# A change to a kernel

A Trainium2 kernel in raw Bass. Each change is traced through the code before it is run; then its result is given, and at the end why.

## The inputs

From the reference program:

~~~python
kernel_name = 'mk_early_fusion_d1_tok_img512_r4_66f2b7'
~~~

The reference program's inputs, by name, type and shape:

~~~text
x: float32 [32, 128, 50, 3]
txt: float32 [32, 128, 128]
L0_tok_W0: float32 [3, 64]
L0_tok_as0: float32 [4, 16]
L0_tok_ad0: float32 [4, 16]
L0_tok_bg0: float32 [64]
L0_tok_R0: float32 [3, 64]
L0_tok_g0: float32 [64]
L0_tok_b0: float32 [64]
L0_tok_W1: float32 [64, 128]
L0_tok_as1: float32 [4, 32]
L0_tok_ad1: float32 [4, 32]
L0_tok_bg1: float32 [128]
L0_tok_R1: float32 [64, 128]
L0_tok_g1: float32 [128]
L0_tok_b1: float32 [128]
L0_tok_W2: float32 [128, 64]
L0_tok_as2: float32 [4, 16]
L0_tok_ad2: float32 [4, 16]
L0_tok_bg2: float32 [64]
L0_tok_R2: float32 [128, 64]
L0_tok_g2: float32 [64]
L0_tok_b2: float32 [64]
L0_tok_fpW: float32 [3200, 128]
L0_tok_fpb: float32 [128]
L0_tok_fng: float32 [128]
L0_tok_fnb: float32 [128]
L0_tok_edge_index: int32 [2, 148]
L0_attn_w_k1: float32 [128, 128]
L0_attn_w_k2: float32 [128, 128]
L0_attn_w_v1: float32 [128, 128]
L0_attn_w_v2: float32 [128, 128]
L0_attn_w_q1: float32 [128, 128]
L0_attn_w_q2: float32 [128, 128]
L0_attn_conv_k_w: float32 [128, 1, 4]
L0_attn_conv_k_b: float32 [128]
L0_attn_conv_v_w: float32 [128, 1, 4]
L0_attn_conv_v_b: float32 [128]
L0_attn_conv_q_w: float32 [128, 1, 4]
L0_attn_conv_q_b: float32 [128]
L0_attn_gate_d_w: float32 [128, 128]
L0_attn_gate_d_b: float32 [128]
L0_attn_gate_lr_w: float32 [128, 128]
L0_attn_gate_lr_b: float32 [128]
L0_attn_gate_m_w: float32 [128, 128]
L0_attn_gate_m_b: float32 [128]
L0_attn_w_out: float32 [128, 128]
L0_attn_mem_w1: float32 [256, 128]
L0_attn_mem_w2: float32 [128, 256]
L0_attn_mom1: float32 [256, 128]
L0_attn_mom2: float32 [128, 256]
L0_ffn_router_w: float32 [8, 128]
L0_ffn_w1: float32 [8, 512, 128]
L0_ffn_b1: float32 [8, 512]
L0_ffn_w2: float32 [8, 128, 512]
L0_ffn_b2: float32 [8, 128]
~~~

## The kernel

This version passes the check below. Parts that the changes do not touch are left out, as marked.

~~~python
import numpy as np
import concourse.bass as bass
from concourse import mybir
from contextlib import ExitStack
G, J, DIN = 4096, 50, 3
HEADS = 4
F0, F1, F2 = 64, 128, 64
P = 128
GH = 2
STEPS = G // (P * GH)
J_EDGES = 2 * (J - 1) + J
CJ = 4
NCH = (J + CJ - 1) // CJ
NCOL = CJ * P
JP = NCH * CJ
JS = 10
AR = 3 * JS * HEADS
NT = [NCH, GH * NCH, NCH]
T0 = [0, NCH, 3 * NCH]
TASKS = 4 * NCH
AGG = TASKS - NCH
TOK = GH * 2 * P
E, FF = 8, 512
MT = FF // P
HID = 256
GROUPS1, GROUPS2 = (J + 1) * 7, (J + 1) * 4
GROUPS = GROUPS1 + GROUPS2
VR = GH * NCH
SR = 8 * NCH
C1S = (NCH + 1) // 2
SR1 = C1S * GH * 8
RR = 3 * VR
NEG = -3.0e38
EPS = 1e-5
def joints(c):
    return min(CJ, J - CJ * c)
def task(l, n):
    return (n // GH, n % GH) if l == 1 else (n, None)
def build(nc, A, out):
    fp32, bf16, i32, u32 = mybir.dt.float32, mybir.dt.bfloat16, mybir.dt.int32, mybir.dt.uint32
    ALU, ACT = mybir.AluOpType, mybir.ActivationFunctionType
    ctx = ExitStack()
    with ctx:
        def sb(name, shape, dt=fp32):
            return ctx.enter_context(nc.sbuf_tensor(name, shape, dt))
        def sem(name):
            return ctx.enter_context(nc.semaphore(name))
        consts = {}
        def const(name):
            consts[name] = sb("c_" + name, list(A[name].shape))[:]
            return consts[name]
# ... lines 52 to 54 left out
        def setup_const(name, dtype=fp32):
            p, n = A[name].shape
            consts[name] = X2f[0:p, setup_at[0]:setup_at[0] + n].bitcast(dtype)
            setup_at[0] += n
            return consts[name]
# ... lines 60 to 73 left out
        VEC = {n: k for k, n in enumerate(["bg1", "bg2", "g0", "b0", "g1", "b1", "g2", "b2",
                                           "cb", "cw0", "cw1", "cw2", "cw3"])}
        FB1 = len(VEC)
        def v(name):
            return vec[:, VEC[name]:VEC[name] + 1]
# ... lines 79 to 86 left out
        bgc = sb("bgc", [P, 2])
        sel1 = sb("sel1b", [AR, JS, P], bf16)
        sel2 = sb("sel2b", [AR, JS, F2], bf16)
        selr1 = sb("selr1b", [RR, GH * NCH, P], bf16)
        selr2 = sb("selr2b", [RR, NCH, P], bf16)
# ... lines 92 to 95 left out
        NS = GH * (JP + 2) * 8
        R = sb("R", [P, 2 * NS + 6 * N4])
        DX = R[:, 0:2 * NCOL].rearrange("p (a n) -> p a n", a=2)
        DR = R[:, 2 * NCOL:6 * NCOL].rearrange("p (g a n) -> p g a n", g=GH, a=2)
        TA = R[:, 6 * NCOL:8 * NCOL].rearrange("p (a n) -> p a n", a=2)
        S = R[:, 0:NS].rearrange("p (a j r) -> p a j r", a=GH, r=8)
# ... lines 102 to 106 left out
        AT = sb("AT", [AR, 2, GH, 2 * CJ * P], bf16)
        NY = GH * NCH * CJ * 16
        y0 = 2 * MT * TOK + 3 * N4
        Y = X2f[:, y0:y0 + NY].rearrange("p (c a j r) -> p c a j r", c=NCH, a=GH, r=16)
        YT = X2f[:, y0 + NY:y0 + NY + NCH * P]
# ... lines 112 to 116 left out
        Td = X1[:, t0 + 12 * J:t0 + 24 * J].rearrange("p (j r) -> p j r", j=J)
        F0b = X1[:, t0 + 24 * J:t0 + 24 * J + 3 * N4].rearrange("p (a n) -> p a n", a=3)
        m0 = y0 + NY + NCH * P
        M0 = X2f[:, m0:m0 + N4]
        Al0 = X2f[:, m0 + N4:m0 + 3 * N4].rearrange("p (a n) -> p a n", a=2)
        HS = [R[:, k * NCOL:(k + 1) * NCOL] for k in (0, 1, 4)]
        TB = sb("TB", [P, NCOL])
        def edge_scores(l):
            at = X2f[:, 2 * MT * TOK:2 * MT * TOK + 3 * N4] if l < 2 else X1[:, 0:3 * N4]
            return at.rearrange("p (k a n) -> p k a n", k=3, a=GH)
        def score_rows(l):
            at = X2f[0:SR1, 0:2 * NCOL] if l < 2 else X1[0:SR, 4 * NCOL:6 * NCOL]
            return at.rearrange("p (g n) -> p g n", g=2)
        SQ = sb("SQ", [P, 2, NCOL])
        EH = J_EDGES // 2
        EN = SQ[0:EH, 1, 0:4]
        HOT_S = SQ[0:EH, 0, 0:2 * J].rearrange("e (t j) -> e t j", t=2)
        HOT_D = SQ[0:EH, 0, 2 * J:2 * J + 2 * JP].rearrange("e (t j) -> e t j", t=2)
        CN = R[:, 2 * NCOL:2 * NCOL + J * JP // 2].bitcast(bf16).rearrange("p (j i) -> p j i", j=J)
# ... lines 136 to 138 left out
        GM, GD, GW, GR = (R[:, g0 + k * N4:g0 + (k + 1) * N4] for k in range(4))
        GK = SQ[:, 0, 2 * P:2 * P + JP]
        XJ = SQ[:, 1, 0:2 * P].rearrange("p (g n) -> p g n", g=GH)
        HG = SQ[:, 0, 0:2 * P].rearrange("p (g n) -> p g n", g=GH)
        GY = X1[:, 0:GH * J * 12].rearrange("p (g j r) -> p g j r", g=GH, r=12)
        GT4 = X1[:, GH * J * 12:GH * J * 12 + J * 12].rearrange("p (j h d) -> p j h d", h=HEADS, d=DIN)
        NVR = CJ * VR
        VW = TA[0:VR, 1, :]
        VB = TA[:, 0, 0:NVR]
        RV = TB[:, 0:NVR]
        RN = DX[:, 0, 0:NVR]
        RG = DX[:, 1, 0:CJ * RR // 2].bitcast(bf16).rearrange("p (q k n) -> p q k n", q=CJ, k=3)
        RP = sb("RP", [RR, NCOL], bf16)
# ... lines 152 to 159 left out
        XT = R[:, 0:TOK]
        Q1, QD, KN, GT = (X1[:, k * NCOL:(k + 1) * NCOL] for k in range(4))
        QC = sb("QC", [P, GH, 3 + 2 * P])
        QS = SQ[:, 0, :]
        MH = TA
        RT = TB[:]
# ... lines 166 to 172 left out
        HD = X2f[:, 0:2 * MT * TOK].rearrange("p (a m t) -> p a m t", a=2, m=MT)
        bank = [ctx.enter_context(nc.psum_tensor(f"bank{i}", [P, NCOL], fp32)) for i in range(8)]
        bD, bV = bank[0], bank[5]
        bA = [[bank[1], bank[2]], [bank[6], bank[7]]]
        bZ = [bank[3], bank[4]]
        c_loaded = sem("c_loaded")
# ... lines 179 to 190 left out
        at_ps = sem("at_ps")
        at_act = sem("at_act")
        at_dve = sem("at_dve")
        y_pad = sem("y_pad")
        y_ok = sem("y_ok")
        yt_ps = sem("yt_ps")
        yt_sb = sem("yt_sb")
        a_ps = sem("a_ps")
# ... lines 199 to 261 left out
        NCONST = len(consts)
        @block.sync
        def _(sp):
# ... lines 265 to 268 left out
            for gh in range(GH):
                sp.dma_start(X0[:, gh, :, :], A["x"][0, gh]).then_inc(x0_in, 16)
            def step(s, chain):
                sp.wait_ge(y_ok, s + 2)
                for gh in range(GH):
                    sp.dma_start(X0[:, gh, :, :], A["x"][s + 1, gh]).then_inc(x0_in, 16)
                sp.wait_ge(ho_ok, s + 1)
                for gh in range(GH):
                    sp.dma_start(Hf[:, 2 * gh + 1, :], A["txt"][s, gh]).then_inc(txt_in, 16)
# ... lines 278 to 286 left out
        def _(pool):
# ... lines 288 to 296 left out
            nc.gpsimd.memset(Y[:].rearrange("p c a j r -> p (c a j r)"), 1.0).then_inc(y_pad, 1)
            def step(s, chain):
                if chain:
                    pool.wait_ge(parts_ok, s * 2 + 1)
                for c in range(NCH) if chain else ():
                    n = joints(c) * P
                    last = min(NCH - 1, (CJ * c + joints(c)) // CJ)
# ... lines 304 to 323 left out
        def _(pe):
# ... lines 325 to 347 left out
            def keep_warm(k, b=bV):
                for _ in range(k):
                    mm(b[:], sel1[:, 0, :], sel1[:, 0:4, :].rearrange("p j f -> p (j f)"), start=True, stop=True)
            def neighbours_any(s, l):
                nt = NT[l]
                ng = (nt + 3) // 4
                def group(jp1, g):
                    gi = s * GROUPS + (0 if l == 1 else GROUPS1) + jp1 * ng + g
                    pe.wait_ge(g_use, gi + 1)
# ... lines 357 to 368 left out
                with pe.Fori(0, J) as jp:
                    pe.wait_ge(g_parts, (s * 2 + (l - 1)) * J + jp + 1)
                    for gh in range(GH):
                        atp = bank[gh][:].bitcast(bf16)
                        for t in range(2):
                            for q in range(CJ):
                                o = (t * CJ + q) * P
                                nc.tensor.transpose(atp[0:AR, o:o + P],
                                                    Pt[:, gh * CJ + q, t, :, :].rearrange("p k n -> p (k n)"), identb[:])
                    pe.wait_ge(g_xj, (s * 2 + (l - 1)) * J + jp + 1)
# ... lines 379 to 386 left out
                    for g in range(ng):
                        group(jp + 1, g)
                        for n in range(4 * g, min(4 * g + 4, nt)):
                            c, gh = task(l, n)
                            cols, o, b = joints(c) * P, (c // JS) * NCOL, bank[2 + n % 4]
                            if l == 1:
                                last = mm(b[:, 0:cols], sel1[:, c % JS, :], AT[:, 0, gh, o:o + cols], start=True, stop=True)
                            else:
                                for h in range(GH):
                                    last = mm(b[64 * h:64 * h + 64, 0:cols], sel2[:, c % JS, :], AT[:, 0, h, o:o + cols],
                                              start=True, stop=True)
                        last.then_inc(g_mm, 1)
            def step(s, chain):
                pe.wait_ge(y_ok, s + 2)
                pe.wait_ge(hid_sb, s * E * MT + 1)
                for b in range(4):
                    for c in range(4 * b, min(4 * b + 4, NCH)):
# ... lines 404 to 406 left out
                for l in range(3):
                    base, a0 = T0[l], T0[l] - NCH
                    if l == 0:
                        pe.wait_ge(yt_sb, s * 4 + 4)
                    else:
                        pe.wait_ge(sr_sb, s * 2 + l)
                        SC = score_rows(l)
                        nr = SR1 if l == 1 else SR
                        for b in range(2):
                            for q in range(CJ):
                                last = nc.tensor.transpose(bank[6 + b][:, q * nr:q * nr + nr], SC[:, b, q * P:q * P + P],
                                                           ident[0:nr, 0:nr])
                        last.then_inc(s_ps, 1)
                    def alpha_parts():
                        pe.wait_ge(exp_ok, s * 3 + l + 1)
                        keep_warm(32)
                        pe.wait_ge(parts_ok, s * 2 + l)
                        for k in range(4):
                            atp = bA[k // 2][k % 2][:].bitcast(bf16)
                            for t in range(2):
                                for q in range(CJ):
                                    src = Pt[:, k * CJ + q, t, :, :].rearrange("p k n -> p (k n)")
                                    o = (t * CJ + q) * P
                                    last = nc.tensor.transpose(atp[0:AR, o:o + P], src, identb[:])
                            last.then_inc(at_ps, 1)
                        pe.wait_ge(at_act, s * 4 + 2 * l)
                        pe.wait_ge(at_dve, s * 4 + 2 * l)
                    def product_d(n):
                        c, gh = task(l, n)
                        k, cols = a0 + n, joints(c) * P
                        o = c * NCOL
                        if k > 0:
                            pe.wait_ge(d_sb, s * AGG + k)
                        if l == 1:
                            pe.wait_ge(dx_ok, s * NCH + c + 1)
                            mm(bD[:, 0:cols], W1[64 * gh:64 * gh + 64, :], DX[64 * gh:64 * gh + 64, c % 2, 0:cols],
                               start=True, stop=True).then_inc(d_ps, 1)
                        else:
                            mm(bD[0:64, 0:cols], W2[:], X2[:, 0, o:o + cols], start=True, stop=True)
                            mm(bD[64:128, 0:cols], W2[:], X2[:, 1, o:o + cols], start=True, stop=True)\
                                .then_inc(d_ps, 1)
                    def spread_alpha(n):
                        c, gh = task(l, n)
                        k, cols = a0 + n, joints(c) * P
                        if k >= 2:
                            pe.wait_ge(t_ok, s * AGG + k)
                        o = (c // JS) * NCOL
                        for sign in range(2):
                            b = bA[k % 2][sign]
                            if l == 1:
                                last = mm(b[:, 0:cols], sel1[:, c % JS, :], AT[:, sign, gh, o:o + cols], start=True, stop=True)
                            else:
                                for g in range(GH):
                                    last = mm(b[64 * g:64 * g + 64, 0:cols], sel2[:, c % JS, :],
                                              AT[:, sign, g, o:o + cols], start=True, stop=True)
                        last.then_inc(a_ps, 1)
                    def own(n):
                        c, gh = task(l, n)
                        k, cols = base + n, joints(c) * P
                        o = c * NCOL
                        z = bZ[k % 2]
                        if k >= 2:
                            pe.wait_ge(zs_ok, s * TASKS + k - 1)
                            pe.wait_ge(sq_ok, s * TASKS + k - 1)
                        if l == 0:
                            for j in range(joints(c)):
# ... lines 473 to 481 left out
                    def plus_neighbours(n):
                        c, gh = task(l, n)
                        k, cols = base + n, joints(c) * P
                        pe.wait_ge(t_ok, s * AGG + k - NCH + 2)
                        mm(bZ[k % 2][:, 0:cols], (C1 if l == 1 else C2)[:], TA[:, (k - NCH) % 2, 0:cols],
                           start=False, stop=True, skip_group_check=(l == 2)).then_inc(z_ps, 1)
                    def variance(n):
                        c, gh = task(l, n)
                        k, cols = base + n, joints(c) * P
                        pe.wait_ge(sq_ok, s * TASKS + k + 1)
                        row = c if gh is None else gh * NCH + c
                        mm(bV[0:VR, 0:cols], (V1 if l == 1 else V2)[:, VR - 1 - row:2 * VR - 1 - row], SQ[:, k % 2, 0:cols],
                           start=(n == 0), stop=(n == NT[l] - 1), skip_group_check=True).then_inc(v_ps, 1)
                    def spread_rstd(n):
                        c, gh = task(l, n)
                        k, cols = base + n, joints(c) * P
                        if n >= 4:
                            pe.wait_ge(u_ok, s * TASKS + k - 3)
                        sel = selr2[:, c, :] if gh is None else selr1[:, gh * NCH + c, :]
                        mm(bA[n % 2][n // 2 % 2][:, 0:cols], sel, RP[:, 0:cols], start=True, stop=True)\
                            .then_inc(r_ps, 1)
                    def scores(n):
# ... lines 504 to 516 left out
                    def projection(n):
                        pe.wait_ge(x_ok, s * TASKS + base + n + 1)
                        for j in range(CJ * n, CJ * n + joints(n)):
                            for gh in range(GH):
                                r = slice(64 * gh, 64 * gh + 64)
                                last = mm(bank[3 + gh][:, 0:P], X1[r, j * P:j * P + P], fpW[r, j * P:j * P + P],
                                          start=(j == 0), stop=(j == J - 1))
                        if n == NCH - 1:
                            last.then_inc(fp_ps, 1)
                    early = 2 if l and chain else 0
                    for n in range(early):
                        own(n)
                    if l == 2 and chain:
                        product_d(0)
                    if l and chain:
                        alpha_parts()
                    elif l:
                        neighbours_any(s, l)
                    for n in range(NT[l] + 2):
                        if l and n < NT[l] and chain:
                            spread_alpha(n)
                            if l == 1:
# ... lines 539 to 616 left out
                def up(e):
                    for m in range(MT):
                        k = e * MT + m
                        if k >= 4:
                            pe.wait_ge(hid_sb, s * E * MT + k - 2)
                        mm(bank[4 + k % 4][:], w1[:, (e * MT + m) * P:(e * MT + m + 1) * P], XT[:], start=True, stop=True)\
                            .then_inc(hid_ps, 1)
                def down(e):
                    pe.wait_ge(hid_sb, s * E * MT + (e + 1) * MT + 1)
                    if e >= 2:
                        pe.wait_ge(acc_ok, s * E + e)
                    for t in range(4):
                        b = bank[e % 2][:, t * P:t * P + P]
                        for m in range(MT):
                            last = mm(b, HD[:, e % 2, m, t * P:t * P + P], w2[:, (e * MT + m) * P:(e * MT + m + 1) * P],
                               start=(m == 0), stop=(m == MT - 1))
                    last.then_inc(eo_ps, 1)
                up(0)
# ... lines 635 to 656 left out
        def _(act):
            A_ = nc.scalar.activation
            act.wait_ge(setup_ps, 1)
            A_(W0bd[:].rearrange("p j f -> p (j f)"), bank[3][:], ACT.Copy)
            A_(sel1[:].rearrange("p j f -> p (j f)"), sel1f[:], ACT.Copy)
            A_(sel2[:].rearrange("p j f -> p (j f)"), sel2f[:], ACT.Copy)
            A_(selr1[:].rearrange("p j f -> p (j f)"), selr1f[:], ACT.Copy)
            A_(selr2[:].rearrange("p j f -> p (j f)"), selr2f[:], ACT.Copy)
            A_(identb[:], ident[:], ACT.Copy).then_inc(setup_sb, 1)
            def softmax_any(s, l):
                for again in range(2):
                    with act.Fori(0, J) as jp:
                        if l == 1 and again:
                            A_(XJ[:, 0, :], X1[:, bass.ds(jp * P, P)], ACT.Copy).then_inc(g_xj, 1)
                        if l == 2 and again:
                            A_(XJ, X2[:, :, bass.ds(jp * P, P)], ACT.Copy).then_inc(g_xj, 1)
                        act.wait_ge(ge_in, ((s * 3 + l) * 2 + again) * J + jp + 1)
                        A_(GW, GW, ACT.Exp).then_inc(ge_out, 1)
                        if l and again:
                            act.wait_ge(g_tp, (s * 2 + (l - 1)) * J + jp + 1)
                            for gh in range(GH):
                                A_(AT[:, 0, gh, :], bank[gh][0:AR, :].bitcast(bf16), ACT.Copy)
                            if l == 1:
                                A_(HG[:, 0, :], bank[6][:, 0:P], ACT.Copy)
                                A_(HG[:, 1, :], bank[7][:, 0:P], ACT.Copy).then_inc(g_at, 1)
                            else:
                                A_(HG[:, 0, :], bank[6][:, 0:P], ACT.Copy).then_inc(g_at, 1)
            def numerators(s, l, F):
                act.wait_ge(f_ok, s * 3 + l + 1)
                A_(F[:].rearrange("p k n -> p (k n)"), F[:].rearrange("p k n -> p (k n)"), ACT.Exp).then_inc(exp_ok, 1)
            def step(s, chain):
                for l in range(3):
                    base, a0 = T0[l], T0[l] - NCH
                    if l:
                        act.wait_ge(sr_ps, s * 2 + l)
                        SC = score_rows(l)
                        nr = SR1 if l == 1 else SR
                        A_(SC[:, 0, :], bank[3][0:nr, :], ACT.Copy)
                        A_(SC[:, 1, :], bank[4][0:nr, :], ACT.Copy).then_inc(sr_sb, 1)
                        act.wait_ge(s_ps, s * 2 + l)
                        for gh in range(GH):
                            if l == 2:
                                last = A_(S[:, gh, 1:JP + 1, :].rearrange("p (c q) r -> p q c r", q=CJ),
                                          bank[6 + gh][:, 0:CJ * SR].rearrange("p (q c r) -> p q c r", q=CJ, r=8), ACT.Copy)
                            else:
                                for b, chunks in ((0, C1S), (1, NCH - C1S)):
                                    j0 = 1 + CJ * C1S * b
                                    t = bank[6 + b][:, 0:CJ * SR1].rearrange("p (q c g r) -> p q c g r", q=CJ, c=C1S, g=GH)
                                    last = A_(S[:, gh, j0:j0 + CJ * chunks, :].rearrange("p (c q) r -> p q c r", q=CJ),
                                              t[:, :, 0:chunks, gh, :], ACT.Copy)
                        last.then_inc(s_sb, 1)
                    if l and not chain:
                        softmax_any(s, l)
                    if l and chain:
                        numerators(s, l, Fb)
                        for k in range(2):
                            act.wait_ge(at_ps, s * 8 + 4 * (l - 1) + k + 1)
                            A_(AT[:, 0, k, :], bA[0][k][0:AR, :].bitcast(bf16), ACT.Copy).then_inc(at_act, 1)
                    if l == 0:
                        for b in range(4):
                            act.wait_ge(yt_ps, s * 4 + b + 1)
                            n = min(4, NCH - 4 * b) * P
                            A_(YT[:, 4 * b * P:4 * b * P + n], bank[4 + b][:, 0:n], ACT.Copy).then_inc(yt_sb, 1)
                    def take_d(n):
                        c, gh = task(l, n)
                        k, cols = a0 + n, joints(c) * P
                        act.wait_ge(d_ps, s * AGG + k + 2)
                        if l == 1:
                            if n >= 2:
                                act.wait_ge(t_ok, s * AGG + k)
                            A_(DR[:, gh, c % 2, 0:cols], bD[:, 0:cols], ACT.Copy).then_inc(d_sb, 1)
                        else:
                            if n >= 3:
                                act.wait_ge(t_ok, s * AGG + k - 1)
                            A_(HS[c % 3][:, 0:cols], bD[:, 0:cols], ACT.Copy).then_inc(d_sb, 1)
                    def square(n):
                        c, gh = task(l, n)
                        k, cols = base + n, joints(c) * P
                        act.wait_ge(z_ps, s * TASKS + k + 1)
                        if k >= 2:
                            act.wait_ge(v_ps, s * TASKS + k - 1)
                        bias = bgc[:, l - 1:l] if l else 0.0
                        o = c * NCOL
                        dst = X2[:, gh, o:o + cols] if l == 1 else X1[:, o:o + cols]
                        A_(dst, bZ[k % 2][:, 0:cols], ACT.Identity, bias=bias).then_inc(zs_ok, 1)
                        A_(SQ[:, k % 2, 0:cols], bZ[k % 2][:, 0:cols], ACT.Square, bias=bias).then_inc(sq_ok, 1)
                    def gelu(n):
                        c, gh = task(l, n)
                        k, cols = base + n, joints(c) * P
                        o = c * NCOL
                        act.wait_ge(u_ok, s * TASKS + k + 1)
                        dst = X2[:, gh, o:o + cols] if l == 1 else X1[:, o:o + cols]
                        A_(dst, dst, ACT.Gelu, bias=v(f"b{l}"), scale=v(f"g{l}"))\
                            .then_inc(x_ok, 1)
                    if l == 2 and chain:
                        take_d(0)
                    for n in range(NT[l] + 1):
                        if l == 1 and n < NT[l] and chain:
                            take_d(n)
                        if l == 2 and n + 1 < NT[l] and chain:
                            take_d(n + 1)
                        if 1 <= n <= NT[l]:
                            square(n - 1)
                    act.wait_ge(v_ps, s * TASKS + base + NT[l])
                    A_(VW, bV[0:VR, :], ACT.Copy).then_inc(vw_sb, 1)
                    A_(carrier[:, 2:3], mhalf[:], ACT.Gelu)
                    act.wait_ge(rg_ps, s * 3 + l + 1)
                    A_(RP[:], bank[0][0:RR, 0:NCOL // 2].bitcast(bf16), ACT.Copy).then_inc(rp_ok, 1)
                    for n in range(NT[l]):
                        gelu(n)
                act.wait_ge(xt_ps, s * 2 + 1)
                A_(XT[:], bank[1][:], ACT.Copy).then_inc(xt_sb, 1)
                act.wait_ge(q1_ps, s + 1)
                A_(Q1, bank[2][:], ACT.Silu).then_inc(q1_sb, 1)
                act.wait_ge(q2_ps, s + 1)
                A_(QC[:, :, 3:], bank[3][:].rearrange("p (b t) -> p b t", b=GH), ACT.Copy).then_inc(q2_sb, 1)
                act.wait_ge(cv_ok, s + 1)
                A_(QD, QD, ACT.Silu, bias=v("cb")).then_inc(cs_self, 1)
                act.wait_ge(cs_self, s + 1)
                A_(QS, QD, ACT.Square).then_inc(cs_ok, 1)
                for m in range(2):
                    act.wait_ge(mh_ps, s * 2 + m + 1)
                    A_(MH[:, m, :], bank[6 - m][:], ACT.Silu).then_inc(mh_sb, 1)
                act.wait_ge(rt_ps, s + 1)
                A_(RT[:], bank[7][:], ACT.Copy).then_inc(rt_sb, 1)
                if chain:
                    numerators(s + 1, 0, F0b)
                act.wait_ge(xt_ps, s * 2 + 2)
                A_(XT[:], bank[1][:], ACT.Copy).then_inc(xt_sb, 1)
                act.wait_ge(lgm_ok, s + 1)
                A_(LG[:].rearrange("p t e -> p (t e)"), LG[:].rearrange("p t e -> p (t e)"), ACT.Exp)\
                    .then_inc(rexp_ok, 1)
                for k in range(E * MT):
                    e, m = k // MT, k % MT
                    if k == 2 * MT:
                        act.wait_ge(gt_ps, s + 1)
                        A_(GT[0:E, :], bank[3][0:E, :], ACT.Copy).then_inc(gt_sb, 1)
                    act.wait_ge(hid_ps, s * E * MT + k + 1)
                    if e >= 2 and m == 0:
                        act.wait_ge(eo_ps, s * E + e)
                    A_(HD[:, e % 2, m, :], bank[4 + k % 4][:], ACT.Gelu,
                       bias=vec[:, FB1 + k:FB1 + k + 1]).then_inc(hid_sb, 1)
                act.wait_ge(acc_ok, s * E + E + 1)
                for gh in range(GH):
                    act.dma_start(out[s, gh].rearrange("h p d -> p h d"), Ho[:, 2 * gh:2 * gh + 2, :])\
                        .then_inc(stored, 16)
                if not chain:
                    softmax_any(s + 1, 0)
            act.wait_ge(flag_ok, 1)
            graph = act.value_load(flag[0:1, 0:1])
            with act.If(graph == 0):
                numerators(0, 0, F0b)
                with act.Fori(0, STEPS) as s:
                    step(s, True)
            with act.If(graph != 0):
                softmax_any(0, 0)
# ... lines 813 to 816 left out
        def _(dve):
            TT, TS, STT = nc.vector.tensor_tensor, nc.vector.tensor_scalar, nc.vector.scalar_tensor_tensor
            LINKS_ANY = 133
            LINKS_FIRST, LINKS_FIRST_ANY = 25, 9
            LINKS = 225
# ... lines 822 to 834 left out
            for t in range(2):
                TS(HOT_S[:, t, :], iota[0:EH, 0:J], EN[:, t:t + 1], None, ALU.is_equal)
                last = TS(HOT_D[:, t, :], iota[0:EH, :], EN[:, 2 + t:3 + t], None, ALU.is_equal)
            last.then_inc(hot_ok, 1)
            dve.wait_ge(cn_ps, 1)
# ... lines 840 to 851 left out
            def step(s, chain, warm_up=False):
                per_step, first = (LINKS, LINKS_FIRST) if chain else (LINKS_ANY, LINKS_FIRST_ANY)
                links[0] = 0 if warm_up else first
                def link(ins):
                    links[0] += 1
                    ins.then_inc(dve_link, 1)
                    dve.wait_ge(dve_link, s * per_step + links[0])
                def write_y(gh, heads12):
                    for c0, c1 in ((0, NCH - 1), (NCH - 1, NCH)):
                        a, b = CJ * c0, min(CJ * c1, J)
                        w4 = (b - a) // (c1 - c0)
                        for r0, src in ((0, heads12[:, a:b, :]), (12, X0[:, gh, a:b, :])):
                            n = src.shape[2]
                            last = nc.vector.tensor_copy(Y[:, c0:c1, gh, 0:w4, r0:r0 + n],
                                                         src.rearrange("p (c j) r -> p c j r", j=w4))
                    return last
                def sets(fn, rows16, *tensors):
                    for t, (m0, m1) in enumerate(((0, JS), (JS, NCH))):
                        last = fn(lambda k: Pt[:, 0:rows16, t, k, 0:(m1 - m0) * 4],
                                  *(x.rearrange("p (q n) -> p q n", n=NCH * 4)[:, :, m0 * 4:m1 * 4] for x in tensors))
                    return last
# ... lines 873 to 888 left out
                def exponents_chain(l, Fb, Mx):
                    ef = edge_scores(l).rearrange("p k a n -> p (k a n)")
                    ff = Fb[:].rearrange("p k n -> p (k n)")
                    link(STT(ff, ef, 0.2, ef, ALU.mult, ALU.max))
                    link(TT(Mx[:], Fb[:, 0, :], Fb[:, 1, :], ALU.max))
                    link(TT(Mx[:], Mx[:], Fb[:, 2, :], ALU.max))
                    TT(Fb[:], Fb[:], Mx[:].unsqueeze(1).to_broadcast([P, 3, N4]), ALU.subtract).then_inc(f_ok, 1)
                def alphas_chain(t, l, Fb, Mx, Al):
                    dve.wait_ge(exp_ok, t * 3 + l + 1)
                    link(TT(Mx[:], Fb[:, 0, :], Fb[:, 1, :], ALU.add))
                    link(TT(Mx[:], Mx[:], Fb[:, 2, :], ALU.add))
                    link(nc.vector.reciprocal(Mx[:], Mx[:]))
                    link(TT(Al[:], Fb[:, 1:3, :], Mx[:].unsqueeze(1).to_broadcast([P, 2, N4]), ALU.mult))
                def attend_chain(l):
                    edges_chain(l, S)
                    exponents_chain(l, Fb, Mx)
                    alphas_chain(s, l, Fb, Mx, Al)
                    alf, ref = Al.rearrange("p s n -> p (s n)"), Res.rearrange("p s n -> p (s n)")
                    link(sets(lambda part, al, re: nc.vector.tensor_copy(part(0), al), 16, alf, ref))
                    link(sets(lambda part, al, re: TT(re, al, part(0), ALU.subtract), 16, alf, ref))
                    link(sets(lambda part, al, re: nc.vector.tensor_copy(part(1), re), 16, alf, ref))
                    sets(lambda part, al, re: TT(part(2), re, part(1), ALU.subtract), 16, alf, ref).then_inc(parts_ok, 1)
                    for k in range(2):
                        dve.wait_ge(at_ps, s * 8 + 4 * (l - 1) + k + 3)
                        nc.vector.tensor_copy(AT[:, 1, k, :], bA[1][k][0:AR, :].bitcast(bf16))\
                            .then_inc(at_dve, 1)
                def scores_0(gh):
                    sg, s2 = S0[:, gh, 1:J + 1, :], S2[:, gh, 1:J + 1, :]
                    for d in range(DIN):
                        xd = X0[:, gh, :, d:d + 1].to_broadcast([P, J, 8])
                        ad = A0b[:, d:d + 1, :].to_broadcast([P, J, 8])
                        if d == 0:
                            TT(sg, xd, ad, ALU.mult)
                        else:
                            link(TT(s2, xd, ad, ALU.mult))
                            link(TT(sg, sg, s2, ALU.add))
                def pad_scores(S):
                    nc.vector.memset(S[:, :, 0, :], 0.0)
                    link(nc.vector.memset(S[:, :, J + 1:, :], 0.0))
                def coordinates_0(gh):
                    def al(k):
                        o = gh * JP * HEADS
                        return Al0[:, k, o:o + J * HEADS].rearrange("p (j h) -> p j h", h=4)\
                            .unsqueeze(3).to_broadcast([P, J, HEADS, DIN])
                    def heads(a):
                        return a.unsqueeze(2).to_broadcast([P, J, HEADS, DIN])
                    def t4(t):
                        return t[:].rearrange("p j (h d) -> p j h d", h=HEADS)
# ... lines 937 to 940 left out
                    return write_y(gh, Tc)
                def attend_0(t, part):
                    if part == 0:
                        dve.wait_ge(x0_in, t * 32 + 32)
                        scores_0(0)
                    elif part == 1:
                        scores_0(1)
                        nc.vector.tensor_tensor(dX0[:, :, 1:J, :].rearrange("p a j d -> p a (j d)"),
                                                X0[:, :, 1:J, :].rearrange("p a j d -> p a (j d)"),
                                                X0[:, :, 0:J - 1, :].rearrange("p a j d -> p a (j d)"), ALU.subtract)
                        pad_scores(S0)
                    elif not chain:
                        if part == 2:
                            attend_any(t, 0)
                    elif part == 2:
                        edges_chain(0, S0)
                    elif part == 3:
                        exponents_chain(0, F0b, M0)
                    elif part == 4:
                        alphas_chain(t, 0, F0b, M0, Al0)
                    elif part == 5:
                        dve.wait_ge(y_pad, t + 1)
                        link(coordinates_0(0))
                    else:
                        coordinates_0(1).then_inc(y_ok, 1)
                def attend_any(s, l):
                    Sl = S if l else S0
                    def per_gh(x, gh):
                        x = x[:, gh * JP * HEADS:(gh + 1) * JP * HEADS]
                        if l == 0:
                            return x.rearrange("p (j h) -> p j h", h=4)
                        return x.rearrange("p (q m h) -> p q m h", q=CJ, h=4)
                    def order(x):
                        if l == 0:
                            return x
                        return x.rearrange("p (m q) h -> p q m h", q=CJ)
                    def every_joint(x):
                        if l == 0:
                            return x.unsqueeze(1).to_broadcast([P, JP, 4])
                        return x.unsqueeze(1).unsqueeze(1).to_broadcast([P, CJ, NCH, 4])
                    def counts(jp):
                        return order(CN[:, jp, :].unsqueeze(2).to_broadcast([P, JP, 4]))
                    def scores(jp):
                        for gh in range(GH):
                            TT(per_gh(GW, gh), every_joint(Sl[:, gh, jp + 1, 0:4]), order(Sl[:, gh, 1:JP + 1, 4:8]), ALU.add)
                        TS(GK, CN[:, jp, :], 0.0, NEG, ALU.is_equal, ALU.mult)
                        dve.drain()
                        STT(GW, GW, 0.2, GW, ALU.mult, ALU.max)
                        dve.drain()
                        for gh in range(GH):
                            TT(per_gh(GW, gh), per_gh(GW, gh), order(GK.unsqueeze(2).to_broadcast([P, JP, 4])), ALU.add)
                        dve.drain()
                    def numerators(jp, again):
                        scores(jp)
                        TT(GW, GW, GM, ALU.subtract).then_inc(ge_in, 1)
                        dve.wait_ge(ge_out, ((s * 3 + l) * 2 + again) * J + jp + 1)
                        for gh in range(GH):
                            TT(per_gh(GW, gh), per_gh(GW, gh), counts(jp), ALU.mult)
                        dve.drain()
# ... lines 1000 to 1006 left out
                    with dve.Fori(0, J) as jp:
                        numerators(jp, 0)
                        TT(GD, GD, GW, ALU.add)
                        dve.drain()
                    TS(GD, GD, 0.5, None, ALU.max)
                    dve.drain()
                    nc.vector.reciprocal(GD, GD)
                    dve.drain()
                    if l == 0:
                        nc.vector.memset(GY.rearrange("p g j r -> p (g j r)"), 0.0)
                        dve.drain()
                        with dve.Fori(0, J) as jp:
                            numerators(jp, 1)
                            TT(GW, GW, GD, ALU.mult)
                            dve.drain()
# ... lines 1022 to 1035 left out
                    def group(jp1, g, fn):
                        gi = s * GROUPS + (0 if l == 1 else GROUPS1) + jp1 * ng + g
                        dve.wait_ge(g_mm, gi + 1)
                        for n in range(4 * g, min(4 * g + 4, nt)):
                            c, gh = task(l, n)
                            cols, o = joints(c) * P, c * NCOL
                            dst = X2[:, gh, o:o + cols] if l == 1 else X1[:, o:o + cols]
                            last = fn(dst, bank[2 + n % 4][:, 0:cols], gh or 0, joints(c))
                        last.then_inc(g_use, 1)
                    for g in range(ng):
                        group(0, g, lambda dst, src, gh, k: TS(dst, src, -1.0, None, ALU.mult))
                    def add_source(dst, src, gh, k):
                        h = HG[:, gh, :].unsqueeze(1).to_broadcast([P, k, P])
                        TT(TB[:, 0:k * P].rearrange("p (j g) -> p j g", j=k), src.rearrange("p (j g) -> p j g", j=k), h, ALU.mult)
                        dve.drain()
                        last = TT(dst, dst, TB[:, 0:k * P], ALU.add)
                        dve.drain()
                        return last
                    with dve.Fori(0, J) as jp:
                        numerators(jp, 1)
                        TT(GW, GW, GD, ALU.mult)
                        dve.drain()
# ... lines 1058 to 1065 left out
                        for g in range(ng):
                            group(jp + 1, g, add_source)
                def newton(y, v, t, done=None):
                    link(STT(t, y, -0.5, v, ALU.mult, ALU.mult))
                    link(TT(t, t, y, ALU.mult))
                    ins = STT(y, t, 1.5, y, ALU.add, ALU.mult)
                    if done is None:
                        link(ins)
                    else:
                        ins.then_inc(done, 1)
                def rsqrt(y, v, t, done=None):
                    link(TS(t.bitcast(i32), v.bitcast(i32), 1, None, ALU.logical_shift_right))
                    link(TS(y.bitcast(i32), t.bitcast(i32), -1.0, float(0x5f3759df), ALU.mult, ALU.add))
                    for k in range(3):
                        newton(y, v, t, done if k == 2 else None)
                if warm_up:
                    for part in range(7):
                        attend_0(s, part)
                    assert links[0] == first, links[0]
                    return
                for l in range(3):
                    base, a0 = T0[l], T0[l] - NCH
                    if l:
                        dve.wait_ge(s_sb, s * 2 + l)
                        pad_scores(S)
                        if chain:
                            attend_chain(l)
                        else:
                            attend_any(s, l)
                    def neighbours(n):
                        c, gh = task(l, n)
                        k, cols = a0 + n, joints(c) * P
                        slot = gh or 0
                        if not chain:
                            if k >= 2:
                                dve.wait_ge(z_ps, s * TASKS + NCH + k - 1)
# ... lines 1102 to 1119 left out
                        dve.wait_ge(t_ok, s * AGG + k + 1)
                        ap, am = bA[k % 2]
                        ta = TA[:, k % 2, :]
                        TT(ta[:, 0:cols], ap[:, 0:cols], DR[:, slot, c % 2, 0:cols], ALU.mult)
# ... lines 1124 to 1129 left out
                    def normalise(n):
                        c, gh = task(l, n)
                        k, cols = base + n, joints(c) * P
                        o = c * NCOL
                        dve.wait_ge(r_ps, s * TASKS + k + 1)
                        dst = X2[:, gh, o:o + cols] if l == 1 else X1[:, o:o + cols]
                        TT(dst, dst, bA[n % 2][n // 2 % 2][:, 0:cols], ALU.mult).then_inc(u_ok, 1)
                    if l:
                        for n in range(NT[l]):
                            neighbours(n)
                    dve.wait_ge(vt_ps, s * 3 + l + 1)
                    link(TS(VB, bank[0][:, 0:NVR], EPS, None, ALU.add))
                    rsqrt(RV, VB, RN)
                    vp, rp = (x.rearrange("p (q n) -> p q n", q=CJ) for x in (VB, RV))
# ... lines 1144 to 1150 left out
                def stats(srcs):
                    n = len(srcs)
                    for t, src in enumerate(srcs):
                        last = nc.vector.bn_stats(st[:, t, :], src)
                    link(last)
                    nc.vector.memset(carrier[:, 1:2], 0.0)
                    for t in range(n):
                        last = nc.vector.bn_aggr(mv[:, t, :], st[:, t, :])
                    link(last)
                    link(TS(rv[:, 0:n], mv[:, 0:n, 1], EPS, None, ALU.add))
                    rsqrt(rs[:, 0:n], rv[:, 0:n], rt[:, 0:n])
                dve.wait_ge(fp_ps, s + 1)
                pose = Hf[:].rearrange("p (g h) d -> p g h d", g=GH)[:, :, 0, :]
                def row(k):
                    return rows[:, k * P:k * P + P].unsqueeze(1).to_broadcast([P, GH, P])
# ... lines 1166 to 1179 left out
                last.then_inc(h_ok, 1)
                if chain:
                    attend_0(s + 1, 0)
                    attend_0(s + 1, 1)
                dve.wait_ge(q2_sb, s + 1)
                qd = QD.rearrange("p (b t) -> p b t", b=GH)
                link(TS(qd, QC[:, :, 3:3 + 2 * P], v("cw3"), None, ALU.mult))
                for k in range(3):
                    ins = STT(qd, QC[:, :, k:k + 2 * P], v(f"cw{k}"), qd, ALU.mult, ALU.add)
                    if k < 2:
                        link(ins)
                ins.then_inc(cv_ok, 1)
                dve.wait_ge(ss_ps, s + 1)
                link(TS(rv[:], bank[4][:, 0:4], 1e-24, None, ALU.max))
                rsqrt(rs[:], rv[:], rt[:], nr_ok)
                dve.wait_ge(nb_ps, s + 1)
                TT(KN, QD, bank[5][:], ALU.mult).then_inc(kn_ok, 1)
                if chain:
                    attend_0(s + 1, 2)
                    attend_0(s + 1, 3)
                dve.wait_ge(o_ps, s + 1)
                dve.wait_ge(stored, s * 32 + 1)
                hof, hff = Ho[:].rearrange("p t d -> p (t d)"), Hf[:].rearrange("p t d -> p (t d)")
                link(TT(hof, bank[0][:], hff, ALU.add))
                stats([Ho[:, t, :] for t in range(4)])
                for t in range(4):
                    last = TS(Xn[:, t, :], Ho[:, t, :], mv[:, t, 0:1], rs[:, t:t + 1], ALU.subtract, ALU.mult)
                last.then_inc(ho_ok, 1)
                dve.wait_ge(lg_ps, s + 1)
                lg3 = bank[2][:, 0:32].rearrange("p (t e) -> p t e", t=4)
                link(nc.vector.tensor_reduce(mx4[:], lg3, mybir.AxisListType.X, ALU.max))
                m3 = mx4[:].unsqueeze(2).to_broadcast([P, 4, 8])
                TT(LG[:], lg3, m3, ALU.subtract).then_inc(lgm_ok, 1)
                dve.wait_ge(rexp_ok, s + 1)
                link(nc.vector.tensor_reduce(den4[:], LG[:], mybir.AxisListType.X, ALU.add))
                link(nc.vector.reciprocal(den4[:], den4[:]))
                link(TT(PB[:], LG[:], den4[:].unsqueeze(2).to_broadcast([P, 4, 8]), ALU.mult))
                nc.vector.memset(carrier[:, 1:2], 0.0)
                for t in range(4):
                    last = nc.vector.max(top[:, t, :], PB[:, t, :])
                link(last)
                nc.vector.memset(carrier[:, 1:2], 0.0)
                for t in range(4):
                    last = nc.vector.max_index(tix[:, t, :], top[:, t, :], PB[:, t, :])
                link(last)
                link(nc.vector.tensor_copy(tif[:], tix[:]))
                link(TT(mx4[:], top[:, :, 0], top[:, :, 1], ALU.add))
                link(TS(mx4[:], mx4[:], 1e-9, None, ALU.add))
                link(nc.vector.reciprocal(mx4[:], mx4[:]))
                link(TT(gw[:], top[:, :, 0:2], mx4[:].unsqueeze(2).to_broadcast([P, 4, 2]), ALU.mult))
                i3 = iota8[:].rearrange("p (t e) -> p t e", t=4)
                for k in range(2):
                    g = gate if k == 0 else gtmp
                    link(TT(g[:], i3, tif[:, :, k:k + 1].to_broadcast([P, 4, 8]), ALU.is_equal))
                    link(TT(g[:], g[:], gw[:, :, k:k + 1].to_broadcast([P, 4, 8]), ALU.mult))
                TT(gate[:], gate[:], gtmp[:], ALU.add).then_inc(gate_ok, 1)
                dve.wait_ge(gate_ok, s + 1)
                dve.wait_ge(bo_ps, s + 1)
                link(TT(hof, bank[2][:], hof, ALU.add))
                for e in range(E):
                    dve.wait_ge(eo_ps, s * E + e + 2)
                    if e:
                        dve.wait_ge(acc_ok, s * E + e + 1)
                    for t in range(4):
                        last = STT(Ho[:, t, :], bank[e % 2][:, t * P:t * P + P], gate[:, t, e:e + 1], Ho[:, t, :],
                                   ALU.mult, ALU.add)
                    last.then_inc(acc_ok, 1)
                    if chain and e < 3:
                        attend_0(s + 1, 4 + e)
                if not chain:
                    for part in range(7):
                        attend_0(s + 1, part)
                assert links[0] == per_step + first, links[0]
            dve.wait_ge(flag_ok, 1)
            graph = dve.value_load(flag[0:1, 0:1])
# ... lines 1255 to 1262 left out
def _layout(i):
# ... lines 1264 to 1272 left out
    def blocks(s, d):
        h, c = s.shape
        r = np.zeros((h, c, 2, h), f)
        for k in range(h):
            r[k, :, 0, k] = s[k]
            r[k, :, 1, k] = d[k]
        return r.reshape(h * c, 2 * h)
    def twice(x, axis=0):
        return np.concatenate([x, x], axis)
# ... lines 1282 to 1294 left out
    o["edges"] = t["edge_index"].reshape(2, 2, J_EDGES // 2).transpose(2, 0, 1).reshape(J_EDGES // 2, 4)
    o["iota"] = np.broadcast_to(np.arange(JP, dtype=f)[None], (P, JP))
    apart = np.arange(J)[:, None] - np.arange(JP)[None]
    chain = ((abs(apart) <= 1) & (np.arange(JP) < J)[None]).astype(f)
    o["chain"] = np.broadcast_to(chain.reshape(1, J * JP), (P, J * JP))
    o["W1T"], o["R1T"], o["W1"] = twice(t["W1"].T, 1), twice(t["R1"].T, 1), twice(t["W1"])
    o["W2T"], o["R2T"], o["W2"] = t["W2"].T, t["R2"].T, t["W2"]
    def centre(k):
        return np.eye(k, dtype=f) - f(1.0 / k)
    def twin(x):
        z = np.zeros_like(x)
        return np.block([[x, z], [z, x]])
# ... lines 1307 to 1320 left out
    for name, width in (("sel1", F1), ("sel2", F2)):
        s = np.zeros((3, JS, HEADS, JS, HEADS, width // HEADS), f)
        for j in range(JS):
            for h in range(HEADS):
                s[:, j, h, j, h, :] = 1.0
        o[name] = s.reshape(AR, JS * width)
    cols = [t["bg1"], twice(t["bg2"]), twice(t["g0"]), twice(t["b0"]), t["g1"], t["b1"], twice(t["g2"]), twice(t["b2"]),
            m["conv_q_b"]] + [m["conv_q_w"][:, 0, k] for k in range(4)]
    o["vec"] = np.concatenate([np.stack(cols, 1), n["b1"].reshape(E * MT, P).T], 1)
    o["rows"] = np.broadcast_to(np.concatenate([t["fpb"], t["fng"], t["fnb"]])[None], (P, 3 * P))
    o["fpW"] = twice(t["fpW"].reshape(J, F2, P).transpose(1, 0, 2).reshape(F2, J * P))
    o["wq1"], o["wq2"], o["wout"] = m["w_q1"].T, m["w_q2"].T, m["w_out"].T
# ... lines 1333 to 1335 left out
    o["w1"] = n["w1"].transpose(2, 0, 1).reshape(P, E * FF)
    o["w2"] = n["w2"].transpose(2, 0, 1).reshape(MT, P, E, P).transpose(1, 2, 0, 3).reshape(P, E * FF)
    o["b2"] = n["b2"]
    o["iota8"] = np.broadcast_to(np.tile(np.arange(8, dtype=f), 4)[None], (P, 32))
    return {k: np.ascontiguousarray(x) for k, x in o.items()}
def kernel(**inputs):
# ... lines 1342 to 1346 left out
    for name, a in laid.items():
        arrays[f"in_{name}"] = a
        aps[name] = nc.dram_tensor(f"in_{name}", a.shape, mybir.dt.from_np(a.dtype), kind="ExternalInput").ap()
    out = nc.dram_tensor("out_0", (STEPS, GH, 2, P, P), mybir.dt.float32, kind="ExternalOutput").ap()
# ... lines 1351 to 1354 left out
~~~

## The check

Each version is built for the chip and then run in the instruction-level simulator with its race detector on. The run must end, and the outputs must be finite and agree with the reference within bounds. A version can fail by a data race, a semaphore race, a deadlock, NaN or inf, wrong values, a read of memory that it has not written, or a refusal by the build. The simulator fills memory that was never written with NaN and refuses most reads of bytes that still belong to an earlier tile. The race detector takes semaphore waits and drains, with what follows from them, as order. Queue order serves between TensorE's matmuls and transposes, except in the row-tile case below; on another engine it does not order a compute instruction's write after an earlier compute instruction's read, whatever the distance. It also counts as data races, when nothing orders them, two engines on one PSUM bank and 32-partition quadrant, reads included; two matmuls from different row tiles of one tiling mode into one bank and quadrant; and two Pool instructions in which different Q7 cores both read or both write the same 16 partitions, the cores being counted from each operand's start partition. A wait on an engine's compute instruction covers its earlier compute instructions. Most reads of SBUF or PSUM bytes last written under another tensor's name are refused, padding included.

## Change 1, to the kernel above

~~~diff
--- before.py
+++ after.py
@@ -429,8 +429,6 @@
                                     o = (t * CJ + q) * P
                                     last = nc.tensor.transpose(atp[0:AR, o:o + P], src, identb[:])
                             last.then_inc(at_ps, 1)
-                        pe.wait_ge(at_act, s * 4 + 2 * l)
-                        pe.wait_ge(at_dve, s * 4 + 2 * l)
                     def product_d(n):
                         c, gh = task(l, n)
                         k, cols = a0 + n, joints(c) * P
@@ -451,6 +449,10 @@
                         if k >= 2:
                             pe.wait_ge(t_ok, s * AGG + k)
                         o = (c // JS) * NCOL
+                        if n <= (gh or 0):
+                            tiles = 2 if gh is None else gh + 1
+                            pe.wait_ge(at_act, s * 4 + 2 * l - 2 + tiles)
+                            pe.wait_ge(at_dve, s * 4 + 2 * l - 2 + tiles)
                         for sign in range(2):
                             b = bA[k % 2][sign]
                             if l == 1:
@@ -779,8 +781,6 @@
                     A_(MH[:, m, :], bank[6 - m][:], ACT.Silu).then_inc(mh_sb, 1)
                 act.wait_ge(rt_ps, s + 1)
                 A_(RT[:], bank[7][:], ACT.Copy).then_inc(rt_sb, 1)
-                if chain:
-                    numerators(s + 1, 0, F0b)
                 act.wait_ge(xt_ps, s * 2 + 2)
                 A_(XT[:], bank[1][:], ACT.Copy).then_inc(xt_sb, 1)
                 act.wait_ge(lgm_ok, s + 1)
@@ -791,6 +791,8 @@
                     if k == 2 * MT:
                         act.wait_ge(gt_ps, s + 1)
                         A_(GT[0:E, :], bank[3][0:E, :], ACT.Copy).then_inc(gt_sb, 1)
+                    if k == 2 * MT + 2 and chain:
+                        numerators(s + 1, 0, F0b)
                     act.wait_ge(hid_ps, s * E * MT + k + 1)
                     if e >= 2 and m == 0:
                         act.wait_ge(eo_ps, s * E + e)
@@ -1196,7 +1198,6 @@
                 TT(KN, QD, bank[5][:], ALU.mult).then_inc(kn_ok, 1)
                 if chain:
                     attend_0(s + 1, 2)
-                    attend_0(s + 1, 3)
                 dve.wait_ge(o_ps, s + 1)
                 dve.wait_ge(stored, s * 32 + 1)
                 hof, hff = Ho[:].rearrange("p t d -> p (t d)"), Hf[:].rearrange("p t d -> p (t d)")
@@ -1233,6 +1234,8 @@
                     link(TT(g[:], i3, tif[:, :, k:k + 1].to_broadcast([P, 4, 8]), ALU.is_equal))
                     link(TT(g[:], g[:], gw[:, :, k:k + 1].to_broadcast([P, 4, 8]), ALU.mult))
                 TT(gate[:], gate[:], gtmp[:], ALU.add).then_inc(gate_ok, 1)
+                if chain:
+                    attend_0(s + 1, 3)
                 dve.wait_ge(gate_ok, s + 1)
                 dve.wait_ge(bo_ps, s + 1)
                 link(TT(hof, bank[2][:], hof, ALU.add))
~~~

### Trace

1. Hunks in order.
 - `alpha_parts` (PE) loses its waits `at_act, s*4+2*l` and `at_dve, s*4+2*l`.
 - `spread_alpha` (PE) gains both waits for `n <= (gh or 0)`, with `tiles` = 2 if gh is None, else gh+1. It touches banks 1, 2, 6, 7 and AT.
 - ACT: `numerators(s + 1, 0, F0b)` leaves its place before the second XT copy.
 - ACT: it now runs at `k == 2 * MT + 2` of the hidden loop (f_ok, exp_ok, F0b).
 - DVE: `attend_0(s + 1, 3)` leaves its place after KN.
 - DVE: it now runs after the increment of `gate_ok` (edge scores, F0b, M0).

2. Thresholds. NCH=13, T0=[0,13,39], so a0=0 at l=1 and 26 at l=2. ACT increments at_act once per copy, two per layer and four per step; DVE does the same with at_dve.
 - l=1, n=0: c=0, gh=0, tiles=1, waits for 4s+1.
 - l=1, n=1: gh=1, tiles=2, waits for 4s+2.
 - l=1, n=2: gh=0, `2 <= 0` is false, no wait; n=3 has none either.
 - l=2, n=0: gh=None, tiles=2, waits for 4s+4.
 The last value equals the old one for l=2. Only n=0 at l=1 is weaker.

3. AT reads. At l=1, n=0 both matmuls read `AT[:, sign, 0, ...]`. `AT[:,0,0]` is the first ACT copy and `AT[:,1,0]` the first DVE copy, so 4s+1 on each semaphore covers the reads. At n=1 the gh=1 halves need the second copies, and 4s+2 covers them. Later n inherit that. The operands are sound.

4. Bank writes are a separate question. The transposes go to `bA[k // 2][k % 2]`: k=0 bank 1, k=1 bank 2, k=2 bank 6, k=3 bank 7. ACT drains banks 1 and 2 through `A_(AT[:, 0, k, :], bA[0][k][0:AR, :]...)`; DVE drains 6 and 7. In `spread_alpha(0)` at l=1, k=0, so `b = bA[k % 2][sign]` is bank 1 for sign 0 and bank 2 for sign 1. Is bank 2 free by then? Its reader is the second ACT copy, which raises at_act to 4s+2. PE waited only for 4s+1, the first copy.

5. Could another wait supply that order? `spread_alpha(0)` has k<2, so no t_ok wait. After `alpha_parts()` the printed loop calls `spread_alpha(n)` first. `own(0)` and `own(1)` precede alpha_parts. Inside it, the exp_ok and parts_ok waits come before the transposes that the copies read. at_dve ≥ 4s+1 comes from a DVE instruction gated by `at_ps, s*8 + 3`, a PE increment that says nothing about ACT's second copy. ACT's own queue runs copy 1 after copy 0, so reaching 4s+1 leaves copy 1 still to come or in flight. Nothing orders the sign-1 matmul after it.

6. Size of the overlap: the matmul writes `b[:, 0:cols]` with cols=512, all 128 partitions of bank 2. The ACT copy reads rows 0:120 of the same bank. This is an unordered write against a read, and two engines in the same bank and quadrants. By the Trainium skill's PSUM page such a pair is a collision error with wrong data, not an arbitration. Sign 0 needs only one matmul after the wait, so the conflict is close in time as well.

7. n=1 at l=1 writes banks 6 and 7 after at_dve ≥ 4s+2, so both DVE copies are done. l=2, n=0 has k=26, banks 1 and 2, with both copies awaited. These close.

8. Does the chain branch run? `act.If(graph == 0)` takes it. J_EDGES = 2·49+50 = 148 matches a chain with self loops. The lines that set flag are left out, but the forecast fits the chain inputs.

9. Moved softmax: DVE part 3 (f_ok) precedes the expert loop. Part 4 at e=0 waits for exp_ok, which ACT gives before hidden k=10. ACT at k=8 needs gt_ps, whose gate_ok was given before part 3, and `eo_ps >= 8s+2`, the same value DVE's e=0 awaits. DVE has issued its e=0 accumulation by then, and on PE `down(2)` is the first to need its acc_ok. k=9 needs only up(2), fed by earlier hid_sb. No cycle shows.

10. Memory and counts: HD ends at `2*MT*TOK`, where edge_scores(0) begins, and M0 lies past YT, so the longer life meets no HD write. F0b is at t0+24J in X1; t0's definition is left out. Part 3 keeps its three links within the same step, so the LINKS assertion total stays. f_ok and exp_ok keep their order.

11. Weighing: the deadlock question closed, and so did the AT operands. The weakened wait at l=1, n=0 leaves bank 2's rewrite unordered with ACT's second copy in every chain step. The forecast is a data race report on that PSUM bank in the first step.

Verdict before the run: it fails with a data race (chance of passing: 4 in 100).

### Result

The version failed with a data race.

~~~text
PsumBankConflict: PSUM bank conflict (core 0): PE WRITE(bank2) and the earlier Activation READ(bank2) both use PSUM bank 2, partitions 0-31, and nothing orders them: the earlier instruction is Activation instruction #62 and engine PE is only synchronized with Activation instructions through #61.
Prior Instruction I-4195 : ACT Activation wait:S[at_ps]>=R[Activation_tmp_4192] out=[dt.bfloat16@AT_set+1024:[[4096, 120], [1, 1024]]] in=[dt.bfloat16@bank2_set:[[1024, 120], [1, 1024]], 0, 1, 0] func=ActivationFunctionType.Copy  update:S[at_act]++1
Current Instruction I-790 :  PE Matmult out=[dt.float32@bank2_set:[[512, 128], [1, 512]]] in=[dt.bfloat16@AT_set+2048:[[4096, 120], [1, 512]], dt.bfloat16@sel1b_set:[[1280, 120], [1, 128]]] start_tensor_calc=True stop_tensor_calc=True tile_size=(128, 128) tile_position=(0, 0)  update:S[a_ps]++1
~~~

## Trying a fix

Steps 4 to 6 found it: PE's sign-1 matmul writes bank2 while Activation #62, the copy of bank2, is covered only through #61, the count 4s+1. The at_act wait must cover both copies; at_dve may stay per tile, since banks 6 and 7 wait for n=1.

~~~diff
--- before.py
+++ after.py
@@ -452,5 +452,5 @@
                         if n <= (gh or 0):
                             tiles = 2 if gh is None else gh + 1
-                            pe.wait_ge(at_act, s * 4 + 2 * l - 2 + tiles)
+                            pe.wait_ge(at_act, s * 4 + 2 * l)
                             pe.wait_ge(at_dve, s * 4 + 2 * l - 2 + tiles)
                         for sign in range(2):
~~~

With at_act at 4s+2 before n=0 of layer 1, banks 1 and 2 are both drained before either sign is written, and n=1 waits for both DVE copies before banks 6 and 7. No count changes, and ACT's copies need only at_ps, already issued, so no cycle arises. The risk is the moved softmax, which the first fault may have hidden: its buffers must stay untouched through left-out lines. Its waits and links look sound, so a pass is likely. Chance of passing: 88 in 100.

The patched version passed the check.

The pass bears out that the missing order was between ACT's second copy and PE's write of bank 2, and no race or deadlock shows in the moved softmax; the patched version was not run on a chip. The patch cures the fault. The wait for both ACT copies is needed before the sign-1 matmul, which writes bank 2; the sign-0 matmul before it uses only bank 1 and `AT[:, 0, 0]`, for which the first ACT copy is enough, so that matmul waits for a little more than it needs. It gives up the per-tile wait on `at_act` and keeps the one on `at_dve`. Reassigning the banks at the transposes and both engines' copies is another place to mend.

## Why change 1 failed

The deciding rule is in the check: two engines on one PSUM bank and quadrant need order, even where the operands are ready. The earlier kernel had it from `at_act, s * 4 + 2 * l`, awaited before any spreading. The Trainium skill's PSUM page makes the rule real on the chip: a TensorE write overlapping a ScalarE read in one bank and quadrant raises a collision error and corrupts data. The chip was not run.

The trace in hindsight. The forecast was right, and steps 4 and 5 decided it. The deadlock check in step 9 rested partly on left-out lines, since PE's increment of `gt_ps` and its order against `up` and `down` are not printed. Step 10 left the place of F0b open because `t0` is left out. The patched version leaves the moved softmax pieces alone and passed the simulator, which settles both doubts there; nothing is settled for the chip.

To carry over. When a wait for all copies is split into waits per tile, check both what the consumer reads and which PSUM bank it overwrites: the order in force before each write must cover the other engines' earlier uses of that bank and quadrant, as well as the producer of the operand.
